# A change to a kernel

A Trainium2 kernel in raw Bass. Each change is traced through the code before it is run; then its result is given, and at the end why.

## The inputs

From the reference program:

~~~python
kernel_name = 'mk_adaln_d1_jaxref_r8_395dfc'
_drawn_inputs = setup_inputs
def setup_inputs(seed: int=0):
    np.random.seed(seed)
    _w = jnp.asarray
    def _L0_attn_setup():
        import jax, jax.numpy as jnp
        import numpy as np
        HEADS = 16
        KV_HEADS = 4
        DIM_HEAD = 64
        SCALE = DIM_HEAD ** (-0.5)
        def _rotate_half(x):
            x1, x2 = jnp.split(x, 2, axis=-1)
            return jnp.concatenate((-x2, x1), axis=-1)
        def _rope_freqs(n, d):
            inv_freq = 1.0 / 10000.0 ** (jnp.arange(0, d, 2, dtype=jnp.float32) / d)
            freqs = jnp.einsum('i,j->ij', jnp.arange(n, dtype=jnp.float32), inv_freq)
            return jnp.concatenate((freqs, freqs), axis=-1)
        key = jax.random.key(seed)
        ks = jax.random.split(key, 4)
        b, n, dim = (2, 256, 128)
        inner = HEADS * DIM_HEAD
        s = dim ** (-0.5)
        return {'x': jax.random.normal(ks[0], (b, n, dim), jnp.float32), 'Wq': jax.random.normal(ks[1], (dim, inner), jnp.float32) * s, 'Wkv': jax.random.normal(ks[2], (dim, DIM_HEAD * KV_HEADS * 2), jnp.float32) * s, 'Wo': jax.random.normal(ks[3], (inner, dim), jnp.float32) * s, 'bo': jnp.zeros((dim,), jnp.float32)}
    _L0_attn_in = _L0_attn_setup()
    def _L0_ffn_setup():
        import jax, jax.numpy as jnp
        import numpy as np
        def _binarize(w):
            alpha = jax.lax.stop_gradient(jnp.mean(jnp.abs(w), axis=1, keepdims=True))
            bw = alpha * jnp.sign(w)
            return w + jax.lax.stop_gradient(bw - w)
        key = jax.random.key(seed)
        k1, k2, k3, k4, k5 = jax.random.split(key, 5)
        D, H = (128, 512)
        x = jax.random.normal(k1, (64, 196, D), dtype=jnp.float32)
        w1 = jax.random.normal(k2, (H, D), dtype=jnp.float32) * 0.02
        b1 = jax.random.normal(k3, (H,), dtype=jnp.float32) * 0.02
        w2 = jax.random.normal(k4, (D, H), dtype=jnp.float32) * 0.02
        b2 = jax.random.normal(k5, (D,), dtype=jnp.float32) * 0.02
        return {'x': x, 'w1': w1, 'b1': b1, 'w2': w2, 'b2': b2}
    _L0_ffn_in = _L0_ffn_setup()
    _L0_c = _w((lambda *s: np.random.randn(*s).astype(np.float32) * 0.05)(16, 128))
    _L0_wmod = _w((lambda *s: np.random.randn(*s).astype(np.float32) * 0.05)(128, 6 * 128) * 128 ** (-0.5))
    _d = {'L0_attn_x': _L0_attn_in['x'], 'L0_attn_Wq': _L0_attn_in['Wq'], 'L0_attn_Wkv': _L0_attn_in['Wkv'], 'L0_attn_Wo': _L0_attn_in['Wo'], 'L0_attn_bo': _L0_attn_in['bo'], 'L0_ffn_w1': _L0_ffn_in['w1'], 'L0_ffn_b1': _L0_ffn_in['b1'], 'L0_ffn_w2': _L0_ffn_in['w2'], 'L0_ffn_b2': _L0_ffn_in['b2'], 'L0_c': _L0_c, 'L0_wmod': _L0_wmod}
    _x0 = _d['L0_attn_x']
    _d['L0_attn_x'] = jax.random.normal(jax.random.fold_in(jax.random.key(seed), 1), (16, 256, 128), dtype=_x0.dtype)
    del _x0
    return _d
def setup_inputs(seed=0):
    import zlib
    import numpy as np
    out = dict(_drawn_inputs(seed))
    spreads = {'L0_attn_bo': (0.0, 0.325)}
    factors = {'L0_ffn_w1': 6.708, 'L0_ffn_b1': 8.0, 'L0_ffn_w2': 6.502, 'L0_ffn_b2': 8.0}
    for name, (base, spread) in spreads.items():
        noise = np.random.default_rng([zlib.crc32(name.encode()), seed]).standard_normal(out[name].shape)
        drawn = base * np.exp(spread * noise) if base else spread * noise
        out[name] = jnp.asarray(drawn.astype(out[name].dtype))
    for name, factor in factors.items():
        out[name] = (out[name] * factor).astype(out[name].dtype)
    return out
~~~

## The kernel

This version passes the check below. Parts that the changes do not touch are left out, as marked.

~~~python
from contextlib import ExitStack
import numpy as np
import concourse.bass as bass
from concourse import mybir
F32 = mybir.dt.float32
F32R = mybir.dt.float32r
ALU = mybir.AluOpType
ACT = mybir.ActivationFunctionType
AX = mybir.AxisListType
P = 128
B, N, D = 16, 256, 128
C = N // P
HEADS, KV, DH = 16, 4, 64
GROUP = HEADS // KV
INNER = HEADS * DH
PAIRS = HEADS // 2
QK = HEADS + KV
WIDE = (HEADS + 2 * KV) * DH
FF = 512
KF = FF // P
# ... lines 21 to 37 left out
def unit_banks():
# ... lines 39 to 43 left out
            continue
        if u == ("yT", 0):
            first_half, first_turn = turn % 4, turn
        banks.append(turn % 4)
        turn += 1
# ... lines 49 to 54 stand in the diff
    def __init__(self, t, odd, **holds):
        self.t, self.odd, self.holds = t, odd, holds
        self.number = 2 * t + odd if isinstance(t, int) else None
    def __getattr__(self, name):
        return self.holds.get(name, False)
    def count(self, per, more, batch=0):
        return self.t * (2 * per) + (per * (self.odd + batch) + more)
    def batch(self, ahead):
        return self.t * 2 + (self.odd + ahead)
    def par(self, ahead):
        return (self.odd + ahead) % 2
def attention_steps(eng, body):
    body(Step(-1, 1, prep=True, norm=True))
    body(Step(0, 0, attn=True, prep=True, norm=True))
    with eng.Fori(0, B // 2 - 2) as t:
# ... lines 70 to 83 stand in the diff
            body(Step(t, odd, norm=True, mod=True, ff1=True, ff2=True, store=True))
    for n in range(B - 2, B + 2):
        mlp_step(n // 2, n % 2)
def has(st, u):
    return st.out if u in OUT_UNITS else st.attn if u in LATE_UNITS else st.prep
# ... lines 89 to 92 left out
def slot_order(st, s):
    held = {"scores": st.attn, "pv": st.attn if s >= 1 else st.out, "un": st.attn if s >= 2 else st.out}
    rest, order = units(st, s), []
    for w in WORK:
        if held[w[0]]:
            order.append((None, w))
            if rest and w[0] in ("scores", "pv"):
                order.append(rest.pop(0))
    return order + rest
def nth_unit(st, place):
    mine = sum(has(st, u) for _, u in ALL_UNITS[:place + 1])
    every, late, out = len(ALL_UNITS), len(LATE_UNITS), len(OUT_UNITS)
    first = every - out - late
# ... lines 106 to 118 left out
    before = Step(0, 0, prep=not st.tail, attn=st.number != 0, out=st.number != 0)
# ... lines 120 to 123 left out
def adaln_layer(nc, x, wq, wkv, wo, bo, w1, b1, w2, b2, c, wmod, cos, sin, out):
    ctx = ExitStack()
    with ctx:
        def sb(name, shape, dt=F32):
            return ctx.enter_context(nc.sbuf_tensor(name, shape, dt))
        def sem(name):
            return ctx.enter_context(nc.semaphore(name))
        ident = sb("ident", [P, P])
        ident_r = sb("ident_r", [P, P], F32R)
        minus_half = sb("minus_half", [P, C])
        xa = sb("xa", [P, B, C, D])
        w_all = sb("w_all", [P, WIDE])
# ... lines 136 to 138 left out
        cos_sb = sb("cos_sb", [P, C, DH])
        sin_sb = sb("sin_sb", [P, C, DH])
        w1_sb = sb("w1_sb", [P, KF, D])
        w2_sb = sb("w2_sb", [P, FF])
        alpha1 = sb("alpha1", [P, KF])
        alpha2 = sb("alpha2", [P, 1])
        b1_sb = sb("b1_sb", [P, KF])
# ... lines 146 to 152 stand in the diff
        mod = sb("mod", [P, 6, B])
        gate_sign = sb("gate_sign", [P, B])
        gate_abs = sb("gate_abs", [P, B])
        ga_bo = sb("ga_bo", [P, B])
        gb_alpha = sb("gb_alpha", [P, B])
        gb_b2 = sb("gb_b2", [P, B])
        stats = sb("stats", [P, C, 6])
# ... lines 160 to 163 left out
        xn = sb("xn", [P, C, D])
        h_t = sb("h_t", [P, N])
        h_hi = [sb(f"h_hi{i}", [P, N], F32R) for i in range(2)]
        h_lo = [sb(f"h_lo{i}", [P, N], F32R) for i in range(2)]
# ... lines 168 to 175 left out
        q_hilo = [sb(f"q_hilo{i}", [P, HEADS, N], F32R) for i in range(2)]
# ... lines 177 to 179 left out
        probs = [sb(f"probs{i}", [P, C, 2, N]) for i in range(2)]
        probs_hi = [sb(f"probs_hi{i}", [P, C, 2, N], F32R) for i in range(2)]
        probs_lo = [sb(f"probs_lo{i}", [P, C, 2, N], F32R) for i in range(2)]
        o_un = sb("o_un", [DH + 1, PAIRS, 2, N])
        sums = sb("sums", [P, 16])
        recip = sb("recip", [P, 16])
        recip_hi = sb("recip_hi", [P, 16], F32R)
        recip_lo = sb("recip_lo", [P, 16], F32R)
        recip_parts = [sb(f"recip_parts{i}", [40, N], F32R) for i in range(2)]
        select = sb("select", [64, PAIRS, DH], F32R)
# ... lines 190 to 205 stand in the diff
        w_hi_ready, w_lo_ready = sem("w_hi_ready"), sem("w_lo_ready")
        silu_exp, silu_steps, silu_ready = sem("silu_exp"), sem("silu_steps"), sem("silu_ready")
        c_t_ps, c_t_ready, mod_ps, mod_raw, mod_steps = (
            sem("c_t_ps"), sem("c_t_ready"), sem("mod_ps"), sem("mod_raw"), sem("mod_steps"))
        signs_ready, sign_ps, signs_t_ready = sem("signs_ready"), sem("sign_ps"), sem("signs_t_ready")
        alpha_raw, alpha_ready = sem("alpha_raw"), sem("alpha_ready")
        unit_full = sem("unit_full")
        ln_stats, ln_aggr, ln_var, ln_rstd, ln_out = (
            sem("ln_stats"), sem("ln_aggr"), sem("ln_var"), sem("ln_rstd"), sem("ln_out"))
# ... lines 215 to 218 left out
        ident_r_ready, select_ready = sem("ident_r_ready"), sem("select_ready")
        max_ready, max_t_ready = sem("max_ready"), sem("max_t_ready")
        scores_full, probs_ready, pv_done = sem("scores_full"), sem("probs_ready"), sem("pv_done")
        pool_lo_ready, dve_lo_ready = sem("pool_lo_ready"), sem("dve_lo_ready")
        o_un_ready, recip_ready, recip_hi_ready, recip_lo_ready, o_t_ready = (
            sem("o_un_ready"), sem("recip_ready"), sem("recip_hi_ready"), sem("recip_lo_ready"), sem("o_t_ready"))
        sums_in = [sem(f"sums_in{i}") for i in range(2)]
        recip_in = [sem(f"recip_in{i}") for i in range(2)]
        z_ready, x2_ready = sem("z_ready"), sem("x2_ready")
        mlp_xt_full, mlp_h_ready, mlp_h_hi_ready, mlp_h_lo_ready = (
            sem("mlp_xt_full"), sem("mlp_h_ready"), sem("mlp_h_hi_ready"), sem("mlp_h_lo_ready"))
        ff1_done, gelu_done, ff2_done, mlp_z_ready, mlp_zt_full, y_ready = (
            sem("ff1_done"), sem("gelu_done"), sem("ff2_done"), sem("mlp_z_ready"), sem("mlp_zt_full"), sem("y_ready"))
        y_out = [sem(f"y_out{i}") for i in range(2)]
        block = ctx.enter_context(nc.Block())
        @block.sync
        def _(sp):
            sp.dma_start(xa[:, 0, :, :], x[0].rearrange("(c p) d -> p c d", p=P)).then_inc(x0_in, 16)
            sp.dma_start(c_sb[:, :], c).then_inc(c_in, 16)
            sp.dma_start(wmod_sb[:, :], wmod).then_inc(c_in, 16)
            sp.dma_start(w_all[:, 0:INNER], wq).then_inc(wq_in, 16)
            sp.dma_start(w_all[:, INNER:WIDE], wkv).then_inc(wq_in, 16)
            sp.dma_start(cos_sb[:, :, :], cos.rearrange("(c p) d -> p c d", p=P)).then_inc(rope_in, 16)
            sp.dma_start(sin_sb[:, :, :], sin.rearrange("(c p) d -> p c d", p=P)).then_inc(rope_in, 16)
            sp.dma_start(bo_sb[:, :], bo.rearrange("(p o) -> p o", o=1)).then_inc(bias_in, 16)
# ... lines 244 to 254 stand in the diff
                             q_hilo[st.par(batch)][0:DH, 4 * quarter:4 * quarter + 4, :].bitcast(F32)).then_inc(q_him_in[quarter], 16)
            def maxima(st, quarter, batch):
                sp.wait_ge(max_t_ready, st.count(4, quarter + 1, batch))
                sp.dma_start(q_him[quarter % 2][DH:DH + 1, :, :].bitcast(F32).rearrange("o h (c i) -> o (h c) i", c=C),
                             neg_max_t[quarter % 2][:, :].bitcast(F32)).then_inc(q_him_in[quarter], 16)
            def gather_sums(st, half, batch):
                sp.wait_ge(o_un_ready, st.count(8, 4 * half + 4, batch))
                sp.dma_start(sums[:, :], o_un[DH:DH + 1, 4 * half:4 * half + 4, :, :]
                             .rearrange("o s h (b t) -> o (s h b) t", t=16)).then_inc(sums_in[half], 16)
            def spread_reciprocals(st, half, batch):
                sp.wait_ge(recip_lo_ready, st.count(2, half + 1, batch))
# ... lines 266 to 268 left out
            def step(st):
                if st.attn:
                    maxima(st, 1, 0)
                if st.out:
                    gather_sums(st, 1, -1)
                if st.attn:
                    high_parts(st, 2, 0)
                if st.out:
                    spread_reciprocals(st, 1, -1)
                if st.attn:
                    maxima(st, 2, 0)
                    high_parts(st, 3, 0)
                    maxima(st, 3, 0)
                    gather_sums(st, 0, 0)
                    spread_reciprocals(st, 0, 0)
                if st.prep:
                    high_parts(st, 0, 1)
                    maxima(st, 0, 1)
                    high_parts(st, 1, 1)
# ... lines 288 to 296 left out
        def _(pool):
# ... lines 298 to 305 left out
            def rsqrt(done):
                pool.wait_ge(ln_var, done)
                pool.tensor_tensor(rstd[:, :], var_eps[:, :], minus_half[:, :], ALU.pow).then_inc(ln_rstd, 1)
# ... lines 309 to 322 left out
            def step(st):
                for s in range(PAIRS):
                    if st.norm and s == STATISTICS_AT + 1:
                        rsqrt(st.count(1, 1, 2))
                    for place, w in slot_order(st, s):
                        if w == ("scores", 1):
                            for jc in range(2 if s in ON_POOL else 1):
                                pool.wait_ge(probs_ready, st.count(16, 2 * s + jc + 1))
                                pool.tensor_tensor(probs_lo[s % 2][:, jc, :, :], probs[s % 2][:, jc, :, :],
                                                   probs_hi[s % 2][:, jc, :, :].bitcast(F32),
                                                   ALU.subtract).then_inc(pool_lo_ready, 1)
                        if w[0] == "qkv":
                            rotation(st, *w[1:], 0)
                    for _, w in units(st, s):
                        if w[0] == "qkv":
# ... lines 338 to 350 stand in the diff
            act.activation(c_t[:, :], o_ps[0][:, 0:B], ACT.Copy).then_inc(c_t_ready, 1)
            act.wait_ge(mod_steps, 8)
            act.wait_ge(ident_ready, 1)
            act.activation(ident_r[:, :], ident[:, :], ACT.Copy).then_inc(ident_r_ready, 1)
            for half in range(2):
                act.activation(select[32 * half:32 * half + 32, :, :],
                               ident[0:32, 0:PAIRS].unsqueeze(2).broadcast_to([32, PAIRS, DH]), ACT.Copy).then_inc(select_ready, 1)
            def unit(st, place, u):
                kind, ps, par = u[0], unit_ps[UNIT_BANK[place]], st.par(ahead(u))
                if kind in ("s", "zT", "bc") or (kind == "qkv" and u[2] != 2) or u == ("yT", 0):
                    return
                act.wait_ge(unit_full, nth_unit(st, place))
                if kind == "xT":
                    b = st.batch(1)
                    act.activation(h_t[:, :], ps[:, 0:N], ACT.Identity, scale=mod[:, 1, bass.ds(b, 1)],
                                   bias=mod[:, 0, bass.ds(b, 1)]).then_inc(h_ready, 1)
# ... lines 367 to 371 left out
                if kind == "kt":
                    high = ps[0:DH, :].rearrange("p (g i) -> p g i", g=2)
                    for half in range(2):
                        act.activation(k_hi2[par][half * DH:half * DH + DH, 2 * u[1]:2 * u[1] + 2, :], high,
                                       ACT.Copy).then_inc(k_hi_ready, 1)
                    act.activation(k_lo1[par][0:DH, 2 * u[1]:2 * u[1] + 2, :],
                                   ps[DH:P, :].rearrange("p (g i) -> p g i", g=2), ACT.Copy).then_inc(k_lo_ready, 1)
                if kind == "qt":
                    act.activation(q_hilo[par][:, 2 * u[1]:2 * u[1] + 2, :],
                                   ps[:, :].rearrange("p (h i) -> p h i", h=2), ACT.Copy).then_inc(q_ready, 1)
                if kind == "mT":
                    quarter = u[1]
                    if st.number != (-1, 0, None, None)[quarter]:
                        act.wait_ge(q_him_in[(quarter - 2) % 4], st.count(32, -32 if quarter < 2 else 0, ahead(u) + 1))
                    act.activation(neg_max_t[quarter % 2][:, :], ps[0:4 * C, 0:P], ACT.Copy).then_inc(max_t_ready, 1)
                if kind == "yT":
# ... lines 388 to 393 stand in the diff
                        if place is not None:
                            unit(st, place, w)
                        elif w[0] == "scores":
                            jc = w[1]
                            act.wait_ge(scores_full, st.count(16, 2 * s + jc + 1))
                            act.activation(probs[s % 2][:, jc, :, :].rearrange("p h i -> p (h i)"),
                                           score_ps[jc][:, :], ACT.Exp, scale=SCALE)
                            act.activation(probs_hi[s % 2][:, jc, :, :].rearrange("p h i -> p (h i)"),
                                           score_ps[jc][:, :], ACT.Exp, scale=SCALE).then_inc(probs_ready, 1)
                        elif w[0] == "un":
                            act.wait_ge(pv_done, st.count(8, s - 1))
                            act.activation(o_un[:, (s - 2) % 8, :, :].rearrange("p h i -> p (h i)"), o_ps[s % 2][0:DH + 1, :],
                                           ACT.Copy).then_inc(o_un_ready, 1)
                    for _, w in units(st, s):
                        if w[0] == "qkv":
                            (ch, n), heads = w[1:], 4 if w[2] == 2 else 8
                            k = QKV_ORDER.index((ch, n))
# ... lines 411 to 444 stand in the diff
            def row(b, ch):
                return xa[:, bass.ds(b, 1), ch, :].rearrange("p b d -> p (b d)")
            def statistics(done, b):
                for ch in range(C):
                    ins = dve.bn_stats(stats[:, ch, :], row(b, ch))
                ins.then_inc(ln_stats, 1)
                dve.wait_ge(ln_stats, done)
                dve.memset(pause[:, :], 0.0)
                for ch in range(C):
                    ins = dve.bn_aggr(mean_var[:, ch, :], stats[:, ch, :])
                ins.then_inc(ln_aggr, 1)
                dve.wait_ge(ln_aggr, done)
                dve.tensor_scalar(var_eps[:, :], mean_var[:, :, 1], EPS, None, ALU.add).then_inc(ln_var, 1)
            def normalise_tokens(done, b):
                dve.wait_ge(ln_rstd, done)
                for ch in range(C):
                    ins = dve.tensor_scalar(xn[:, ch, :], row(b, ch), mean_var[:, ch, 0:1], rstd[:, ch:ch + 1],
                                            ALU.subtract, ALU.mult)
                ins.then_inc(ln_out, 1)
            for i in range(2):
# ... lines 465 to 475 stand in the diff
            dve.tensor_copy(mod[:, :, :], o_ps[1][:, 0:6 * B].rearrange("p (k b) -> p k b", k=6)).then_inc(mod_raw, 1)
            dve.wait_ge(mod_raw, 1)
            for k in (1, 4):
                dve.tensor_scalar(mod[:, k, :], mod[:, k, :], 1.0, None, ALU.add)
            dve.wait_ge(bias_in, 16 * (2 + KF))
            for n, k in enumerate((2, 5)):
                dve.tensor_scalar(gate_sign[:, :], mod[:, k, :], 0.0, 2.0, ALU.is_ge, ALU.mult)
# ... lines 483 to 490 left out
                bias, into = ((bo_sb, ga_bo), (b2_sb, gb_b2))[n]
                dve.tensor_scalar(into[:, :], mod[:, k, :], bias[:, 0:1], None, ALU.mult).then_inc(mod_steps, 1)
            def unit(st, place, u):
                kind, ps, par = u[0], unit_ps[UNIT_BANK[place]], st.par(ahead(u))
# ... lines 495 to 500 left out
                if kind == "qkv":
                    ch, n = u[1:]
# ... lines 503 to 520 left out
                if kind == "bc":
                    for h in range(2):
                        ins = dve.tensor_tensor(o_t[h * DH:h * DH + DH, u[1], :], o_un[0:DH, u[1], h, :],
                                                ps[h * DH:h * DH + DH, 0:N], ALU.mult)
                    ins.then_inc(o_t_ready, 1)
                if kind == "zT":
                    b = st.batch(-1)
                    dve.tensor_tensor(xa[:, bass.ds(b, 1), :, :].rearrange("p b c d -> p (b c) d"),
                                      ps[:, 0:N].rearrange("p (c d) -> p c d", c=C),
                                      xa[:, bass.ds(b, 1), :, :].rearrange("p b c d -> p (b c) d"),
                                      ALU.add).then_inc(x2_ready, 1)
            def reciprocals(st, half, batch):
                dve.wait_ge(sums_in[half], st.count(16, 16, batch))
                dve.reciprocal(recip[:, :], sums[:, :]).then_inc(recip_ready, 1)
                dve.wait_ge(recip_ready, st.count(2, half + 1, batch))
                dve.tensor_copy(recip_hi[:, :], recip[:, :]).then_inc(recip_hi_ready, 1)
# ... lines 537 to 550 stand in the diff
                        reciprocals(st, 0, 0)
                    for place, w in slot_order(st, s):
                        if place is not None:
                            unit(st, place, w)
                    if st.attn and s not in ON_POOL:
# ... lines 556 to 590 stand in the diff
            pe.wait_ge(ident_ready, 1)
            pe.wait_ge(silu_ready, 1)
            pe.transpose(o_ps[0][:, 0:B], c_silu[:, :], ident[0:B, 0:B]).then_inc(c_t_ps, 1)
            pe.wait_ge(c_t_ready, 1)
            for k in range(6):
                ins = pe.matmul(o_ps[1][:, k * B:(k + 1) * B], wmod_sb[:, k * D:(k + 1) * D], c_t[:, :], start=True, stop=True)
            ins.then_inc(mod_ps, 1)
# ... lines 598 to 618 left out
            def unit(st, place, u):
                kind, ps, par = u[0], unit_ps[UNIT_BANK[place]], st.par(ahead(u))
# ... lines 621 to 623 left out
                if kind == "xT":
                    pe.wait_ge(ln_out, st.count(1, 1, 1))
                    for ch in range(C):
                        ins = pe.transpose(ps[:, ch * P:(ch + 1) * P], xn[:, ch, :], ident[:, :])
# ... lines 628 to 675 left out
                if kind == "zT":
                    pe.wait_ge(z_ready, st.count(1, 1, -1))
                    for ch in range(C):
                        ins = pe.transpose(ps[:, ch * P:(ch + 1) * P], z_sb[:, ch * P:(ch + 1) * P], ident[:, :])
                ins.then_inc(unit_full, 1)
            def scores(st, s, jc):
                par, g, k = st.par(0), 2 * s // GROUP, 2 * s + jc
                if s % 4 == 0 and jc == 0:
                    pe.wait_ge(k_lo_ready, st.count(2, s // 4 + 1))
                if s % 2 == 0 and jc == 0:
                    pe.wait_ge(q_him_in[s // 2], st.count(32, 32))
                if st.number != 0 or s > 0:
                    pe.wait_ge(probs_ready, st.count(16, k - 1))
                js, hs, ps = slice(jc * P, (jc + 1) * P), slice(2 * s, 2 * s + 2), score_ps[jc]
                pe.matmul(ps[:, :], k_hi2[par][:, g, js],
                          q_hilo[par][:, hs, :].rearrange("p h i -> p (h i)"), start=True, stop=False)
                pe.matmul(ps[:, :], k_lo1[par][:, g, js],
                          q_him[s // 2 % 2][:, s % 2 * 2:s % 2 * 2 + 2, :].rearrange("p h i -> p (h i)"),
                          start=False, stop=True).then_inc(scores_full, 1)
            def product_with_v(st, s, part):
                pair, par = (s - 1) % 8, st.par(0 if s >= 1 else -1)
                i, g = pair % 2, 2 * pair // GROUP
                if part == 0:
                    pe.wait_ge(probs_ready, st.count(16, 2 * s))
                    if st.number != 0 or s >= 3:
                        pe.wait_ge(o_un_ready, st.count(8, s - 2))
                if part >= 2:
                    on_pool, every = sum(q <= pair for q in ON_POOL), 8 + len(ON_POOL)
                    batch = 0 if s >= 1 else -1
                    if part == 3 and pair not in ON_POOL:
                        pe.wait_ge(dve_lo_ready, st.count(16 - every, pair + 1 - on_pool, batch))
                    else:
                        last_first = part == 2 and pair in ON_POOL
                        pe.wait_ge(pool_lo_ready, st.count(every, pair + 1 + on_pool - last_first, batch))
                p, v, chunks = [(probs_hi, v_hi, (0, 1)), (probs_hi, v_lo, (0, 1)),
                                (probs_lo, v_hi, (0,)), (probs_lo, v_hi, (1,))][part]
                for jc in chunks:
                    ins = pe.matmul(o_ps[i][0:DH + 1, :], v[par][:, jc, g, :], p[i][:, jc, :, :].rearrange("p h i -> p (h i)"),
# ... lines 714 to 734 stand in the diff
                        pe.wait_ge(gelu_done, st.count(KF, 0, -1))
                    for k in range(KF):
                        into = ff1_ps[st.par(0)][k // 2][:, (k % 2) * N:(k % 2) * N + N]
                        pe.matmul(into, s1t[:, k, :], h_hi[st.par(0)][:, :], start=True, stop=False)
                        ins = pe.matmul(into, s1t[:, k, :], h_lo[st.par(0)][:, :], start=False, stop=True)
                    ins.then_inc(ff1_done, 1)
                if st.store:
                    pe.wait_ge(mlp_z_ready, st.count(1, 1, -2))
# ... lines 743 to 750 stand in the diff
                        pe.wait_ge(mlp_z_ready, st.count(1, 0, -2))
                    for k in range(KF):
# ... lines 753 to 776 stand in the diff
def rotary_tables():
    inv_freq = (1.0 / 10000.0 ** (np.arange(0, DH, 2, dtype=np.float32) / np.float32(DH))).astype(np.float32)
    freqs = np.arange(N, dtype=np.float32)[:, None] * inv_freq[None, :]
    cos, sin = np.cos(freqs), np.sin(freqs)
    return (np.concatenate([cos, cos], 1).astype(np.float32), np.concatenate([-sin, sin], 1).astype(np.float32))
# ... lines 782 to 793 left out
~~~

## The check

Each version is built for the chip and then run in the instruction-level simulator with its race detector on. The run must end, and the outputs must be finite and agree with the reference within bounds. A version can fail by a data race, a semaphore race, a deadlock, NaN or inf, wrong values, a read of memory that it has not written, or a refusal by the build. The simulator fills memory that was never written with NaN and refuses most reads of bytes that still belong to an earlier tile.

## Change 1, to the kernel above

~~~diff
--- before.py
+++ after.py
@@ -49,6 +49,7 @@
     return banks
 UNIT_BANK = unit_banks()
 STATISTICS_AT, NORMALISE_AT, RECIPROCALS_AT = 4, 6, (6, 2)
+SIGNS_AT = 5
 ON_POOL = (0, 7)
 WORK = [("un",), ("scores", 0), ("scores", 1), ("pv", 0), ("pv", 1), ("pv", 2), ("pv", 3)]
 class Step:
@@ -70,14 +71,18 @@
         body(Step(t, 1, attn=True, prep=True, out=True, norm=True))
         body(Step(t, 2, attn=True, prep=True, out=True, norm=True))
     body(Step(B // 2 - 2, 1, attn=True, prep=True, out=True, norm=True))
-    body(Step(B // 2 - 2, 2, attn=True, prep=True, out=True))
+    body(Step(B // 2 - 2, 2, attn=True, prep=True, out=True, norm=True))
     body(Step(B // 2 - 1, 1, attn=True, out=True))
     body(Step(B // 2, 0, out=True, tail=True))
-def mlp_steps(eng, body):
+def mlp_steps(eng, body, first=False):
     def mlp_step(t, odd):
         n = 2 * t + odd
         body(Step(t, odd, norm=n < B - 2, mod=-1 <= n < B - 1, ff1=0 <= n < B, ff2=1 <= n <= B, store=n >= 2))
-    for n in range(-2, 4):
+    if first:
+        mlp_step(-1, 0)
+        mlp_step(-1, 1)
+        return
+    for n in range(4):
         mlp_step(n // 2, n % 2)
     with eng.Fori(2, B // 2 - 1) as t:
         for odd in range(2):
@@ -146,7 +151,6 @@
         b2_sb = sb("b2_sb", [P, 1])
         bo_sb = sb("bo_sb", [P, 1])
         c_sb = sb("c_sb", [B, D])
-        c_exp = sb("c_exp", [B, D])
         c_silu = sb("c_silu", [B, D])
         c_t = sb("c_t", [P, B])
         wmod_sb = sb("wmod_sb", [P, 6 * D])
@@ -190,16 +194,16 @@
         o_t = sb("o_t", [P, PAIRS, N])
         z_sb = sb("z_sb", [P, N])
         g_sb = [probs[i][:, :, :, :].rearrange("p c h i -> p (c h) i") for i in range(2)]
-        sign1 = w_all[:, 0:FF].rearrange("p (k d) -> p k d", k=KF)
-        sign2 = w_all[:, FF:2 * FF]
-        s1t = q_hilo[0][:, 0:2, :].rearrange("p a (b d) -> p (a b) d", b=2)
-        s2t = o_t[:, 0:2, :].rearrange("p a (b d) -> p (a b) d", b=2)
+        s1t = sb("s1t", [P, KF, P], F32R)
+        sign1 = probs[0][:, 0, :, :].rearrange("p h (k d) -> p (h k) d", k=2)
+        sign2 = probs[0][:, 1, :, :].rearrange("p h i -> p (h i)")
+        s2t = w_all[:, 0:FF].rearrange("p (k f) -> p k f", k=KF)
         g_sb = [probs[i][:, :, :, :].rearrange("p c h i -> p (c h) i") for i in range(2)]
-        y_sb = [w_all[:, 2 * FF + i * C * D:2 * FF + (i + 1) * C * D].rearrange("p (c d) -> p c d", c=C) for i in range(2)]
+        y_sb = [w_all[:, FF + i * C * D:FF + (i + 1) * C * D].rearrange("p (c d) -> p c d", c=C) for i in range(2)]
         def banks(name, n):
             return [ctx.enter_context(nc.psum_tensor(f"{name}{i}", [P, 512], F32)) for i in range(n)]
         score_ps, o_ps, unit_ps = banks("score_ps", 2), banks("o_ps", 2), banks("unit_ps", 4)
-        ff1_ps = [(score_ps[0], score_ps[1]), (unit_ps[2], unit_ps[3])]
+        mlp_xt_ps, mlp_zt_ps, ff1_ps = score_ps[0], score_ps[1], [unit_ps[0:2], unit_ps[2:4]]
         x0_in, x_in, wq_in, wo_in, rope_in = sem("x0_in"), sem("x_in"), sem("wq_in"), sem("wo_in"), sem("rope_in")
         c_in, ffw_in, bias_in = sem("c_in"), sem("ffw_in"), sem("bias_in")
         consts_ready, ident_zero, ident_ready = sem("consts_ready"), sem("ident_zero"), sem("ident_ready")
@@ -244,11 +248,11 @@
             sp.dma_start(b2_sb[:, :], b2.rearrange("(p o) -> p o", o=1)).then_inc(bias_in, 16)
             for k in range(KF):
                 sp.dma_start(b1_sb[:, k:k + 1], b1[k * P:(k + 1) * P].rearrange("(p o) -> p o", o=1)).then_inc(bias_in, 16)
+            sp.dma_start(w1_sb[:, :, :], w1.rearrange("(k p) d -> p k d", p=P)).then_inc(ffw_in, 16)
+            sp.dma_start(w2_sb[:, :], w2).then_inc(ffw_in, 16)
             for b in range(1, B, 5):
                 sp.dma_start(xa[:, b:b + 5, :, :], x[b:b + 5].rearrange("b (c p) d -> p b c d", p=P)).then_inc(x_in, 16)
             sp.dma_start(wo_sb[:, :, :], wo.rearrange("(s p) n -> p s n", p=P)).then_inc(wo_in, 16)
-            sp.dma_start(w1_sb[:, :, :], w1.rearrange("(k p) d -> p k d", p=P)).then_inc(ffw_in, 16)
-            sp.dma_start(w2_sb[:, :], w2).then_inc(ffw_in, 16)
             def high_parts(st, quarter, batch):
                 sp.wait_ge(q_ready, st.count(8, 2 * quarter + 2, batch))
                 sp.dma_start(q_him[quarter % 2][0:DH, :, :].bitcast(F32),
@@ -338,13 +342,14 @@
                             rotation(st, *w[1:], 1)
             rsqrt(1)
             attention_steps(pool, step)
-            with pool.Fori(0, B // 2) as t:
-                rsqrt(t * 2 + (B + 1))
-                rsqrt(t * 2 + (B + 2))
+            rsqrt(B + 2)
+            with pool.Fori(0, B // 2 - 1) as t:
+                rsqrt(t * 2 + (B + 3))
+                rsqrt(t * 2 + (B + 4))
         @block.scalar
         def _(act):
             act.wait_ge(c_in, 32)
-            act.activation(c_exp[:, :], c_sb[:, :], ACT.Exp, scale=-1.0).then_inc(silu_exp, 1)
+            act.activation(c_silu[:, :], c_sb[:, :], ACT.Exp, scale=-1.0).then_inc(silu_exp, 1)
             act.wait_ge(wq_in, 32)
             act.activation(w_hi[:, :], w_all[:, :], ACT.Copy).then_inc(w_hi_ready, 1)
             act.wait_ge(c_t_ps, 1)
@@ -388,6 +393,35 @@
                     b = st.batch(-1)
                     act.activation(z_sb[:, :], ps[:, 0:N], ACT.Identity, scale=mod[:, 2, bass.ds(b, 1)],
                                    bias=ga_bo[:, bass.ds(b, 1)]).then_inc(z_ready, 1)
+            def signs():
+                act.wait_ge(ffw_in, 32)
+                act.activation(sign1[:, :, :], w1_sb[:, :, :], ACT.Sign).then_inc(signs_ready, 1)
+                act.activation(sign2[:, :], w2_sb[:, :], ACT.Sign).then_inc(signs_ready, 1)
+                act.wait_ge(sign_ps, 1)
+                act.activation(s1t[:, :, :], score_ps[0][:, :].rearrange("p (k f) -> p k f", k=KF), ACT.Copy).then_inc(signs_t_ready, 1)
+                act.activation(s2t[:, :, :], score_ps[1][:, :].rearrange("p (k f) -> p k f", k=KF), ACT.Copy).then_inc(signs_t_ready, 1)
+            def mlp_step(st):
+                if st.number == 0:
+                    act.wait_ge(alpha_ready, 1)
+                if st.mod:
+                    b = st.batch(1)
+                    act.wait_ge(mlp_xt_full, st.count(1, 1, 1))
+                    if st.number != -1:
+                        act.wait_ge(mlp_h_lo_ready, st.count(1, 0, 1))
+                    act.activation(h_t[:, :], unit_ps[0][:, 0:N], ACT.Identity, scale=mod[:, 4, bass.ds(b, 1)],
+                                   bias=mod[:, 3, bass.ds(b, 1)]).then_inc(mlp_h_ready, 1)
+                    act.wait_ge(mlp_h_ready, st.count(1, 1, 1))
+                    act.activation(h_hi[st.par(1)][:, :], h_t[:, :], ACT.Copy).then_inc(mlp_h_hi_ready, 1)
+                if st.store:
+                    b, par = st.batch(-2), st.par(0)
+                    act.wait_ge(ff2_done, st.count(1, 1, -2))
+                    act.activation(z_sb[:, :], o_ps[par][:, 0:N], ACT.Identity, scale=gb_alpha[:, bass.ds(b, 1)],
+                                   bias=gb_b2[:, bass.ds(b, 1)]).then_inc(mlp_z_ready, 1)
+                if st.ff1:
+                    act.wait_ge(ff1_done, st.count(1, 1))
+                    for k in range(KF):
+                        act.activation(g_sb[st.par(0)][:, k, :], ff1_ps[st.par(0)][k // 2][:, (k % 2) * N:(k % 2) * N + N],
+                                       ACT.Gelu, scale=alpha1[:, k:k + 1], bias=b1_sb[:, k:k + 1]).then_inc(gelu_done, 1)
             def step(st):
                 for s in range(PAIRS):
                     for place, w in slot_order(st, s):
@@ -411,34 +445,11 @@
                             act.wait_ge(rot_summed, st.count(6, k + 1, 1))
                             act.activation(qk_rot[:, ch, 8 * n:8 * n + heads, 0, :], rot_sum[k % 2][:, 0:heads, :],
                                            ACT.Copy).then_inc(rot_high, 1)
+                    if st.number == -1 and s == SIGNS_AT:
+                        signs()
+                    if st.tail and s == 0:
+                        mlp_steps(act, mlp_step, first=True)
             attention_steps(act, step)
-            act.wait_ge(ffw_in, 32)
-            act.activation(sign1[:, :, :], w1_sb[:, :, :], ACT.Sign).then_inc(signs_ready, 1)
-            act.activation(sign2[:, :], w2_sb[:, :], ACT.Sign).then_inc(signs_ready, 1)
-            act.wait_ge(sign_ps, 1)
-            act.activation(s1t[:, :, :], score_ps[0][:, :].rearrange("p (k f) -> p k f", k=KF), ACT.Copy).then_inc(signs_t_ready, 1)
-            act.activation(s2t[:, :, :], score_ps[1][:, :].rearrange("p (k f) -> p k f", k=KF), ACT.Copy).then_inc(signs_t_ready, 1)
-            act.wait_ge(alpha_ready, 1)
-            def mlp_step(st):
-                if st.mod:
-                    b = st.batch(1)
-                    act.wait_ge(mlp_xt_full, st.count(1, 1, 1))
-                    if st.number != -1:
-                        act.wait_ge(mlp_h_lo_ready, st.count(1, 0, 1))
-                    act.activation(h_t[:, :], unit_ps[0][:, 0:N], ACT.Identity, scale=mod[:, 4, bass.ds(b, 1)],
-                                   bias=mod[:, 3, bass.ds(b, 1)]).then_inc(mlp_h_ready, 1)
-                    act.wait_ge(mlp_h_ready, st.count(1, 1, 1))
-                    act.activation(h_hi[st.par(1)][:, :], h_t[:, :], ACT.Copy).then_inc(mlp_h_hi_ready, 1)
-                if st.store:
-                    b, par = st.batch(-2), st.par(0)
-                    act.wait_ge(ff2_done, st.count(1, 1, -2))
-                    act.activation(z_sb[:, :], o_ps[par][:, 0:N], ACT.Identity, scale=gb_alpha[:, bass.ds(b, 1)],
-                                   bias=gb_b2[:, bass.ds(b, 1)]).then_inc(mlp_z_ready, 1)
-                if st.ff1:
-                    act.wait_ge(ff1_done, st.count(1, 1))
-                    for k in range(KF):
-                        act.activation(g_sb[st.par(0)][:, k, :], ff1_ps[st.par(0)][k // 2][:, (k % 2) * N:(k % 2) * N + N],
-                                       ACT.Gelu, scale=alpha1[:, k:k + 1], bias=b1_sb[:, k:k + 1]).then_inc(gelu_done, 1)
             mlp_steps(act, mlp_step)
         @block.vector
         def _(dve):
@@ -465,11 +476,11 @@
                 dve.memset(recip_parts[i][:, :].bitcast(F32), 0.0)
                 dve.memset(k_lo1[i][DH:DH + 1, :, :].bitcast(F32), 1.0).then_inc(consts_ready, 1)
             dve.wait_ge(silu_exp, 1)
-            dve.tensor_scalar(c_exp[:, :], c_exp[:, :], 1.0, None, ALU.add).then_inc(silu_steps, 1)
+            dve.tensor_scalar(c_silu[:, :], c_silu[:, :], 1.0, None, ALU.add).then_inc(silu_steps, 1)
             dve.wait_ge(silu_steps, 1)
-            dve.reciprocal(c_exp[:, :], c_exp[:, :]).then_inc(silu_steps, 1)
+            dve.reciprocal(c_silu[:, :], c_silu[:, :]).then_inc(silu_steps, 1)
             dve.wait_ge(silu_steps, 2)
-            dve.tensor_tensor(c_silu[:, :], c_sb[:, :], c_exp[:, :], ALU.mult).then_inc(silu_ready, 1)
+            dve.tensor_tensor(c_silu[:, :], c_sb[:, :], c_silu[:, :], ALU.mult).then_inc(silu_ready, 1)
             dve.wait_ge(w_hi_ready, 1)
             dve.tensor_tensor(w_lo[:, :], w_all[:, :], w_hi[:, :].bitcast(F32), ALU.subtract).then_inc(w_lo_ready, 1)
             dve.wait_ge(mod_ps, 1)
@@ -537,14 +548,39 @@
                 dve.wait_ge(recip_hi_ready, st.count(2, half + 1, batch))
                 dve.tensor_tensor(recip_lo[:, :], recip[:, :], recip_hi[:, :].bitcast(F32),
                                   ALU.subtract).then_inc(recip_lo_ready, 1)
+            def alphas():
+                dve.wait_ge(ffw_in, 32)
+                dve.tensor_reduce(alpha1[:, :], w1_sb[:, :, :], AX.X, ALU.add, apply_absolute_value=True)
+                dve.tensor_reduce(alpha2[:, :], w2_sb[:, :], AX.X, ALU.add, apply_absolute_value=True).then_inc(alpha_raw, 1)
+                dve.wait_ge(alpha_raw, 1)
+                dve.tensor_scalar(alpha1[:, :], alpha1[:, :], 1.0 / D, None, ALU.mult)
+                dve.tensor_scalar(gb_alpha[:, :], mod[:, 5, :], alpha2[:, 0:1], 1.0 / FF, ALU.mult, ALU.mult).then_inc(alpha_ready, 1)
+            def mlp_step(st):
+                if st.norm and st.number != -2:
+                    statistics(st.count(1, B + 1, 2), st.batch(2))
+                if st.mod:
+                    dve.wait_ge(mlp_h_hi_ready, st.count(1, 1, 1))
+                    dve.tensor_tensor(h_lo[st.par(1)][:, :], h_t[:, :], h_hi[st.par(1)][:, :].bitcast(F32),
+                                      ALU.subtract).then_inc(mlp_h_lo_ready, 1)
+                if st.norm and st.number != -2:
+                    dve.wait_ge(mlp_xt_full, st.count(1, 0, 2))
+                    normalise_tokens(st.count(1, B + 1, 2), st.batch(2))
+                if st.store:
+                    b, par = st.batch(-2), st.par(0)
+                    dve.wait_ge(mlp_zt_full, st.count(1, 1, -2))
+                    if st.number not in (2, 3):
+                        dve.wait_ge(y_out[par], st.t * 16 + -16)
+                    dve.tensor_tensor(y_sb[par][:, :, :], mlp_zt_ps[:, 0:N].rearrange("p (c d) -> p c d", c=C),
+                                      xa[:, bass.ds(b, 1), :, :].rearrange("p b c d -> p (b c) d"),
+                                      ALU.add).then_inc(y_ready, 1)
             def step(st):
                 for s in range(PAIRS):
                     if st.norm and s == STATISTICS_AT:
                         if st.number == -1:
                             dve.wait_ge(x_in, 48)
-                        statistics(st.count(1, 1, 2), st.batch(2))
+                        statistics(st.count(1, 1, 2), 0 if st.number == B - 2 else st.batch(2))
                     if st.norm and s == NORMALISE_AT:
-                        normalise_tokens(st.count(1, 1, 2), st.batch(2))
+                        normalise_tokens(st.count(1, 1, 2), 0 if st.number == B - 2 else st.batch(2))
                     if st.out and s == RECIPROCALS_AT[1]:
                         reciprocals(st, 1, -1)
                     if st.attn and s == RECIPROCALS_AT[0]:
@@ -556,35 +592,15 @@
                         dve.wait_ge(probs_ready, st.count(16, 2 * s + 2))
                         dve.tensor_tensor(probs_lo[s % 2][:, 1, :, :], probs[s % 2][:, 1, :, :],
                                           probs_hi[s % 2][:, 1, :, :].bitcast(F32), ALU.subtract).then_inc(dve_lo_ready, 1)
+                    if st.number == -1 and s == SIGNS_AT:
+                        alphas()
+                    if st.tail and s == 0:
+                        mlp_steps(dve, mlp_step, first=True)
             dve.wait_ge(x0_in, 16)
             statistics(1, 0)
             normalise_tokens(1, 0)
             dve.wait_ge(rope_in, 32)
             attention_steps(dve, step)
-            dve.wait_ge(ffw_in, 32)
-            dve.tensor_reduce(alpha1[:, :], w1_sb[:, :, :], AX.X, ALU.add, apply_absolute_value=True)
-            dve.tensor_reduce(alpha2[:, :], w2_sb[:, :], AX.X, ALU.add, apply_absolute_value=True).then_inc(alpha_raw, 1)
-            dve.wait_ge(alpha_raw, 1)
-            dve.tensor_scalar(alpha1[:, :], alpha1[:, :], 1.0 / D, None, ALU.mult)
-            dve.tensor_scalar(gb_alpha[:, :], mod[:, 5, :], alpha2[:, 0:1], 1.0 / FF, ALU.mult, ALU.mult).then_inc(alpha_ready, 1)
-            def mlp_step(st):
-                if st.mod:
-                    dve.wait_ge(mlp_h_hi_ready, st.count(1, 1, 1))
-                    dve.tensor_tensor(h_lo[st.par(1)][:, :], h_t[:, :], h_hi[st.par(1)][:, :].bitcast(F32),
-                                      ALU.subtract).then_inc(mlp_h_lo_ready, 1)
-                if st.norm:
-                    if st.number != -2:
-                        dve.wait_ge(mlp_xt_full, st.count(1, 0, 2))
-                    statistics(st.count(1, B + 1, 2), st.batch(2))
-                    normalise_tokens(st.count(1, B + 1, 2), st.batch(2))
-                if st.store:
-                    b, par = st.batch(-2), st.par(0)
-                    dve.wait_ge(mlp_zt_full, st.count(1, 1, -2))
-                    if st.number not in (2, 3):
-                        dve.wait_ge(y_out[par], st.t * 16 + -16)
-                    dve.tensor_tensor(y_sb[par][:, :, :], unit_ps[1][:, 0:N].rearrange("p (c d) -> p c d", c=C),
-                                      xa[:, bass.ds(b, 1), :, :].rearrange("p b c d -> p (b c) d"),
-                                      ALU.add).then_inc(y_ready, 1)
             mlp_steps(dve, mlp_step)
         @block.tensor
         def _(pe):
@@ -714,21 +730,20 @@
                                     start=part == 0 and jc == 0, stop=part == 3)
                 if part == 3:
                     ins.then_inc(pv_done, 1)
-            def step(st):
+            def signs():
+                pe.wait_ge(signs_ready, 2)
+                for k in range(KF):
+                    pe.transpose(score_ps[0][:, k * P:(k + 1) * P], sign1[:, k, :], ident[:, :])
+                for k in range(KF):
+                    ins = pe.transpose(score_ps[1][:, k * P:(k + 1) * P], sign2[:, k * P:(k + 1) * P], ident[:, :])
+                ins.then_inc(sign_ps, 1)
+            def mlp_step(st):
+                if st.number == -2:
+                    pe.wait_ge(probs_ready, 2 * B * PAIRS)
                 if st.number == 0:
-                    pe.wait_ge(consts_ready, 5)
-                    pe.wait_ge(select_ready, 2)
-                    pe.wait_ge(wo_in, 16)
-                for s in range(PAIRS):
-                    for place, w in slot_order(st, s):
-                        if place is not None:
-                            unit(st, place, w)
-                        elif w[0] == "scores":
-                            scores(st, s, w[1])
-                        elif w[0] == "pv":
-                            product_with_v(st, s, w[1])
-            attention_steps(pe, step)
-            def mlp_step(st):
+                    pe.wait_ge(x2_ready, B)
+                if st.number == 1:
+                    pe.wait_ge(o_un_ready, B * PAIRS)
                 if st.ff1:
                     pe.wait_ge(mlp_h_lo_ready, st.count(1, 1))
                     if st.number not in (0, 1):
@@ -743,8 +758,15 @@
                     if st.number != 2:
                         pe.wait_ge(y_ready, st.count(1, 0, -2))
                     for ch in range(C):
-                        ins = pe.transpose(unit_ps[1][:, ch * P:(ch + 1) * P], z_sb[:, ch * P:(ch + 1) * P], ident[:, :])
+                        ins = pe.transpose(mlp_zt_ps[:, ch * P:(ch + 1) * P], z_sb[:, ch * P:(ch + 1) * P], ident[:, :])
                     ins.then_inc(mlp_zt_full, 1)
+                if st.norm:
+                    pe.wait_ge(ln_out, st.count(1, B + 1, 2))
+                    if st.number != -2:
+                        pe.wait_ge(mlp_h_ready, st.count(1, 0, 2))
+                    for ch in range(C):
+                        ins = pe.transpose(mlp_xt_ps[:, ch * P:(ch + 1) * P], xn[:, ch, :], ident[:, :])
+                    ins.then_inc(mlp_xt_full, 1)
                 if st.ff2:
                     pe.wait_ge(gelu_done, st.count(KF, 0))
                     if st.number not in (1, 2):
@@ -753,24 +775,25 @@
                         ins = pe.matmul(o_ps[st.par(-1)][:, 0:N], s2t[:, k, :], g_sb[st.par(-1)][:, k, :],
                                         start=k == 0, stop=k == KF - 1)
                     ins.then_inc(ff2_done, 1)
-                if st.norm:
-                    pe.wait_ge(ln_out, st.count(1, B + 1, 2))
-                    if st.number != -2:
-                        pe.wait_ge(mlp_h_ready, st.count(1, 0, 2))
-                    for ch in range(C):
-                        ins = pe.transpose(unit_ps[0][:, ch * P:(ch + 1) * P], xn[:, ch, :], ident[:, :])
-                    ins.then_inc(mlp_xt_full, 1)
-            pe.wait_ge(signs_ready, 2)
-            pe.wait_ge(probs_ready, 2 * B * PAIRS)
-            pe.wait_ge(o_un_ready, B * PAIRS)
-            pe.wait_ge(z_ready, B)
-            pe.wait_ge(x2_ready, B)
-            for k in range(KF):
-                pe.transpose(score_ps[0][:, k * P:(k + 1) * P], sign1[:, k, :], ident[:, :])
-            for k in range(KF):
-                ins = pe.transpose(score_ps[1][:, k * P:(k + 1) * P], sign2[:, k * P:(k + 1) * P], ident[:, :])
-            ins.then_inc(sign_ps, 1)
-            pe.wait_ge(signs_t_ready, 2)
+            def step(st):
+                if st.number == 0:
+                    pe.wait_ge(consts_ready, 5)
+                    pe.wait_ge(select_ready, 2)
+                    pe.wait_ge(wo_in, 16)
+                    pe.wait_ge(signs_t_ready, 2)
+                for s in range(PAIRS):
+                    for place, w in slot_order(st, s):
+                        if place is not None:
+                            unit(st, place, w)
+                        elif w[0] == "scores":
+                            scores(st, s, w[1])
+                        elif w[0] == "pv":
+                            product_with_v(st, s, w[1])
+                    if st.number == -1 and s == SIGNS_AT:
+                        signs()
+                    if st.tail and s == 0:
+                        mlp_steps(pe, mlp_step, first=True)
+            attention_steps(pe, step)
             mlp_steps(pe, mlp_step)
 _ORDER = ["L0_attn_x", "L0_attn_Wq", "L0_attn_Wkv", "L0_attn_Wo", "L0_attn_bo", "L0_ffn_w1", "L0_ffn_b1",
           "L0_ffn_w2", "L0_ffn_b2", "L0_c", "L0_wmod"]
~~~

### Trace

1. Hunks in order.
 - Adds `SIGNS_AT = 5`.
 - Step 14 gains `norm=True`. `mlp_steps` gains `first` (n = -2, -1 only), and the later call starts at n = 0.
 - Drops `c_exp`; the silu chain runs in place in `c_silu`.
 - `s1t` becomes its own buffer, `sign1`/`sign2` alias `probs[0]`, `s2t` and `y_sb` alias `w_all`. `mlp_xt_ps = score_ps[0]`, `mlp_zt_ps = score_ps[1]`, `ff1_ps = [unit_ps[0:2], unit_ps[2:4]]`.
 - SP: w1/w2 loads move earlier.
 - Pool: the trailing `rsqrt` calls become 18, then 19..32.
 - Scalar: signs move to step -1, s = 5; `mlp_step` is defined before `step`; the first two MLP steps run at tail s = 0.
 - Vector: silu in place, `alphas` moved, batch-0 statistics in step 14, residual add reads `mlp_zt_ps`.
 - Tensor: signs moved, waits redistributed, `norm` placed before `ff2`, transposes write `mlp_xt_ps` and `mlp_zt_ps`.

2. Layer-norm counts. Step 13 uses `st.count(1, 1, 2)` = 16 for batch 15. Step 14 gives 17 and batch 0 by `0 if st.number == B - 2`. MLP step -2 on PE waits `ln_out` at `st.count(1, B + 1, 2)` = -2 + 2 + 17 = 17, and DVE skips statistics for -2. MLP step -1 uses 18, batch 1. Step 13 of the MLP uses 32, batch 15. Pool issues 17 inside step 14 (through `st.norm`), then 18, then pairs 19/20 up to 31/32. The counts close.

3. Can the tail's two MLP steps deadlock? Pool has no norm, attention or rotation work in the tail, so it reaches `rsqrt(B + 2)`. PE at -2 waits `probs_ready` 256, which is met once scalar finishes step 15, and 17 on `ln_out`; it then signals `mlp_xt_full` = 1. Scalar at -1 waits `st.count(1, 1, 1)` = -2 + 2 + 1 = 1 and signals `mlp_h_ready` 1 and `mlp_h_hi_ready` 1. DVE at -1 does statistics 18, waits `mlp_h_hi_ready` 1, signals `mlp_h_lo_ready` 1, waits `mlp_xt_full` 1 and normalises. PE at -1 waits `ln_out` 18 and `mlp_h_ready` `st.count(1, 0, 2)` = 1. There is no cycle.

4. Silu in place. Exp writes `c_silu`, DVE waits `silu_exp`, then `silu_steps` 1 and 2, and the final product signals `silu_ready`, for which PE waits. Each read follows its writer through a semaphore.

5. Signs at step -1. Scalar writes `sign1`/`sign2` into `probs[0]`; PE waits `signs_ready` 2 and transposes into `score_ps`; scalar waits `sign_ps` 1 and copies out. The first scores at step 0 follow `pe.wait_ge(signs_t_ready, 2)`, and the first Exp into `probs[0]` follows scalar's `sign_ps` wait. `s2t` overwrites `w_all[:, 0:512]`, whose DVE reader is the `w_lo` subtraction. DVE signals `w_lo_ready` there, and the projection lines that presumably wait for it are left out, so no finding rests on this. `y_sb` at columns 512..1023 does not overlap `s2t`.

6. Space: `s1t` adds KF*P*4 = 2048 B per partition and `c_exp` returns 512 B, a growth of 1.5 KiB. The total cannot be formed from the printed lines.

7. Names of the MLP banks, reader against writer. z: PE writes `mlp_zt_ps`, DVE reads `mlp_zt_ps[:, 0:N]`; these match. x: PE writes `mlp_xt_ps[:, ch * P:(ch + 1) * P]`, which is `score_ps[0]`. The scalar reader is `act.activation(h_t[:, :], unit_ps[0][:, 0:N], ACT.Identity, ...)`. Is any printed line rebinding `unit_ps[0]`? None does: `score_ps, o_ps, unit_ps` are three separate `banks` calls. Scalar therefore modulates the contents of another bank.

8. What is in `unit_ps[0]` at MLP step -1? An attention unit's old finite output. PE's earlier units precede `mlp_xt_full`, and PE's next unit comes after its wait for `mlp_h_ready` 1, which scalar's read increments. So PE writes are ordered against this first read, and batch 0 merely gets a wrong h.

9. MLP step 0. Scalar waits `alpha_ready`, `mlp_xt_full` `st.count(1, 1, 1)` = 2, and `mlp_h_lo_ready` 1, then reads `unit_ps[0]` for batch 1. PE at step 0 waits `x2_ready` 16 and `mlp_h_lo_ready` `st.count(1, 1)` = 1, skips the gelu wait for number 0, and runs `pe.matmul(into, ...)` with `into = ff1_ps[0][0][:, 0:N]`, which is `unit_ps[0][:, 0:256]`. Does either side wait for the other? `mlp_xt_full` 2 comes from PE's step -1, before ff1(0). `mlp_h_lo_ready` 1 comes from batch 0 and precedes scalar's batch-1 read. `x2_ready` follows scalar's earlier yT work, not this read. Scalar's `ff1_done` wait stands later in its step. Nothing orders the matmul write and the read of the same bytes.

10. A middle trip, n = 2. PE ff1(2) waits `mlp_h_lo_ready` 3 and `gelu_done` `st.count(KF, 0, -1)` = 8 - 4 = 4, both satisfied by scalar's steps 1 and 0. Scalar's step-2 read of `unit_ps[0]` waits `mlp_xt_full` 4 (PE step 1) and `mlp_h_lo_ready` 3. Again neither orders the pair. The pattern repeats at even n through n = 14, the last step with `mod`. At odd n, ff1 writes `unit_ps[2:4]`, and the stale read has no such partner.

11. Is it a bank hazard as well? The Trainium skill's PSUM page says that a TensorE write and a ScalarE read in one bank and quadrant at once raise `PSUM_COLLISION`, the hardware not arbitrating, so a semaphore must guard the bank. None does here.

12. Rest: `s2t` and `g_sb` are both F32 in ff2. `probs[0]` becomes `g_sb` only after `ff1_done` 1, which PE signals past `x2_ready` 16, so every product with v has finished. `y_sb` is guarded by `y_out`.

13. Weighing: the scalar engine was left on `unit_ps[0]` while the transposes moved to `score_ps[0]` and ff1 moved into `unit_ps[0]`. The missing order at step 0 holds on every schedule and is met while the kernel runs. The wrong h, which begins at step -1, would show only when outputs are compared. No source of NaN appears. The forecast is a data race on `unit_ps[0]` between the ff1 matmul and the scalar modulation, with wrong values as the alternative.

Verdict before the run: it fails with a data race (chance of passing: 3 in 100).

### Result

The version failed with a data race.

~~~text
PsumBankConflict: PSUM bank conflict (core 0): Activation READ(unit_ps0) and the earlier DVE READ(unit_ps0) both use PSUM bank 4, partitions 0-31, and nothing orders them: the earlier instruction is DVE instruction #1104 and engine Activation is only synchronized with DVE instructions through #1103.
Prior Instruction I-2928 : DVE TensorTensor wait:S[unit_full]>=759 out=[dt.float32@o_t_set+256:[[2048, 64], [1, 256]]] in=[dt.float32@o_un_set+512:[[4096, 64], [1, 256]], dt.float32@unit_ps0_set:[[512, 64], [1, 256]]] op=AluOpType.mult 
Current Instruction I-1747 : ACT Activation wait:S[mlp_xt_full]>=1 out=[dt.float32@h_t_set:[[256, 128], [1, 256]]] in=[dt.float32@unit_ps0_set:[[512, 128], [1, 256]], dt.float32@mod_set+48:[[96, 128], [1, 1]], dt.float32@mod_set+64:[[96, 128], [1, 1]], 0] func=ActivationFunctionType.Identity  update:S[mlp_h_ready]++1
~~~

## Trying a fix

Step 7 found the stale `unit_ps[0]` operand. The message's ACT Activation, waiting `mlp_xt_full` 1, is that read at MLP step -1. Its partner is DVE #1104, the `bc` multiply waiting `unit_full` 759, while ACT knows DVE through #1103. The read belongs on `mlp_xt_ps`.

~~~diff
--- before.py
+++ after.py
@@ -409,5 +409,5 @@
                     if st.number != -1:
                         act.wait_ge(mlp_h_lo_ready, st.count(1, 0, 1))
-                    act.activation(h_t[:, :], unit_ps[0][:, 0:N], ACT.Identity, scale=mod[:, 4, bass.ds(b, 1)],
+                    act.activation(h_t[:, :], mlp_xt_ps[:, 0:N], ACT.Identity, scale=mod[:, 4, bass.ds(b, 1)],
                                    bias=mod[:, 3, bass.ds(b, 1)]).then_inc(mlp_h_ready, 1)
                     act.wait_ge(mlp_h_ready, st.count(1, 1, 1))
~~~

`mlp_xt_full` now covers the bytes that are read, and the next transpose into `score_ps[0]` waits for `mlp_h_ready`. The first one waits for `probs_ready` 256, so the Exp reads are over. `ff1` enters `unit_ps[0]` only after `x2_ready` 16. No count or space changes. The remaining risk is a later fault that this early stop hid, in the loop or in the aliases of `w_all`; the printed waits there close, so passing is likely. Chance of passing: 88 in 100.

The patched version passed the check.

The run confirms that reading `mlp_xt_ps` clears the report, that nothing it hid fails the check, and that the values agree; it does not show what a chip does, since the patched version was not run on one. The patch cures the fault: `h_t` now comes from the bank that `mlp_xt_full` covers. It adds no wait and gives up no part of the change. The printed lines show no other reader left behind.

## Why change 1 failed

Two engines may not use one PSUM bank and quadrant at the same time, and reads against reads count: the message reports such a pair, and the Trainium skill's PSUM page states the rule. Before the change the MLP transposes wrote `unit_ps[0]` themselves, after PE's wait for `x2_ready` 16, so `mlp_xt_full` covered both the scalar read and DVE's attention reads.

A chip would be harmed. The batch would be modulated from the wrong bank on any schedule, and the page measured `PSUM_COLLISION` with wrong data for ScalarE and VectorE reads that overlap (not run here).

The trace in hindsight. Step 7 decided it, finding the scalar reader left on `unit_ps[0]`. The pair that the trace named was not the reported one.

Step 8 is false in "batch 0 merely gets a wrong h": it tests PE's writes alone, and DVE's `bc` read of the same bank is unordered against this read. Step 13, "the ff1 matmul and the scalar modulation", puts the race at step 0; the message reports it at step -1, against DVE.

The ff1 race of steps 9 and 10 stands in the code, but the failing run stopped before it; the patched version lacks it, since the scalar modulation no longer reads `unit_ps[0]`. Step 5 left `w_lo_ready` and step 6 the space total to omitted lines; the patched version settles both for the check.

To carry over. When a change moves a PSUM result to another bank, look up every reader of the old bank name, and test a leftover read against reads by other engines in that bank and quadrant as well as against writes.
